# A change to a kernel

A Trainium2 kernel in raw Bass. Each change is traced through the code before it is run; then its result is given, and at the end why.

## The inputs

The reference program's inputs, by name, type and shape:

~~~text
x: float32 [32, 512, 640]
ctx_2048: float32 [32, 77, 1024]
L0_xattn_to_q_w: float32 [640, 640]
L0_xattn_to_k_w: float32 [1024, 640]
L0_xattn_to_v_w: float32 [1024, 640]
L0_xattn_to_k_object_w: float32 [1024, 640]
L0_xattn_to_v_object_w: float32 [1024, 640]
L0_xattn_to_k_others_w: float32 [1024, 640]
L0_xattn_to_v_others_w: float32 [1024, 640]
L0_xattn_to_k_ip_w: float32 [1024, 640]
L0_xattn_to_v_ip_w: float32 [1024, 640]
L0_xattn_to_out_w: float32 [640, 640]
L0_xattn_to_out_b: float32 [640]
~~~

## The kernel

This version passes the check below.

~~~python
import concourse.bass as bass
from concourse import mybir
from contextlib import ExitStack
F32, F32R = mybir.dt.float32, mybir.dt.float32r
ALU = mybir.AluOpType
ACT = mybir.ActivationFunctionType
AX = mybir.AxisListType
B, S, C = 32, 512, 640
N_TXT, CA = 77, 1024
HD = 32
P = 128
CC = C // P
KC = CA // P
QT = S // P
HG = P // HD
GK = HG * N_TXT
SQ = 32
KB = -(-N_TXT // SQ)
ROW = (HG - 1) * N_TXT + KB * SQ + 1
CQ = C // (P // SQ)
CK = CA // (P // SQ)
SCALE = HD ** -0.5
TOK = B * N_TXT
HALF = C // 2
DMA = 16
TB = 256
BLOCKS = -(-TOK // TB)
LAST = TOK - (BLOCKS - 1) * TB
WSLOTS = 8
BANKS = 8
OUTS = 4
CTILES = TB // P
def orders(*steps):
    return [[(word[0], int(word[1:] or 0)) for word in step.split()] for step in steps]
TENSOR = orders("S Q0 Q1 Q2 Q3 Q4 P3 V",
                "S Q0 Q1 Q2 Q3 Q4 P4 V",
                "S Q0 Q1 Q2 Q3 Q4 O0 V",
                "S Q0 Q1 Q2 Q3 Q4 O1 V",
                "S O2 Q0 Q1 Q2 Q3 Q4 V")
SCALAR = orders("S0 S1 S2 S3 D3 V",
                "S0 S1 S2 S3 V",
                "S0 S1 S2 S3 V",
                "S0 S1 S2 S3 E0 X0 X1 X2 X3 X4 V",
                "S0 S1 S2 S3 E1 E2 V")
VECTOR = orders("M W Z0 R0 Q R1 T0 Z1 R2 T1 R3 T2 Z2 T3 P3",
                "M W Z3 R0 Q R1 T0 Y0 R2 T1 R3 T2 Y1 T3 P4",
                "M W Z4 R0 Q R1 T0 Y2 R2 T1 R3 T2 Y3 T3 O0",
                "M W Y4 R0 Q R1 T0 R2 T1 R3 T2 T3 X0 X1 O1",
                "M X2 X3 X4 W R0 R1 T0 O2 R2 T1 Q R3 T2 T3")
POOL = orders(*["N0 N1 N2 N3"] * CC)
XT = 3
def tokens_of(j):
    return LAST if j == BLOCKS - 1 else TB
def cross_attention(nc, x, ctx, wq, wk, wv, wo, bias, out):
    k_scratch = nc.dram_tensor("k_scratch", (C, TOK), F32, kind="Internal").ap()
    v_scratch = nc.dram_tensor("v_scratch", (TOK, C), F32, kind="Internal").ap()
    p_scratch = nc.dram_tensor("p_scratch", (2, KB, P, HG * P), F32, kind="Internal").ap()
    with ExitStack() as stack:
        def sbuf(name, shape, dtype=F32):
            return stack.enter_context(nc.sbuf_tensor(name, shape, dtype))
        kept = {
            "x_raw": sbuf("x_raw", [P, 2, S // SQ, CQ]),
            "wq": sbuf("wq_split", [P, 2, CC, C], F32R),
            "wo": sbuf("wo_split", [P, 2, CC, C], F32R),
        }
        x_loaded = stack.enter_context(nc.semaphore("x_loaded"))
        x_v = x.rearrange("b (n q) (i c) -> b i q n c", q=SQ, i=P // SQ)
        out_v = out.rearrange("b (n q) (i c) -> b i q n c", q=SQ, i=P // SQ)
        project_context(nc, ctx, wq, wk, wv, wo, kept, k_scratch, v_scratch, x_v, x_loaded)
        attend(nc, x_v, bias, out_v, kept, k_scratch, v_scratch, p_scratch, x_loaded)
def project_context(nc, ctx, wq, wk, wv, wo, kept, k_scratch, v_scratch, x_v, x_loaded):
    with ExitStack() as stack:
        def sbuf(name, shape, dtype=F32):
            return stack.enter_context(nc.sbuf_tensor(name, shape, dtype))
        def sem(name):
            return stack.enter_context(nc.semaphore(name))
        I = P // SQ
        wq_s, wo_s = kept["wq"], kept["wo"]
        stage = kept["x_raw"][:, :, :, :].rearrange("p a n c -> p (a n c)").rearrange("p (w c) -> p w c", c=C)
        wk_s = sbuf("wk_split", [P, 2, KC, C], F32R)
        wv_s = sbuf("wv_split", [P, 2, KC, C], F32R)
        ctx_raw = sbuf("ctx_raw", [P, 2, TB // SQ, CK])
        ctx_turned = sbuf("ctx_turned", [P, 2, 2, TB])
        ctx_t = [sbuf(f"ctx_t{i}", [P, 2, KC, TB], F32R) for i in range(2)]
        kv_out = sbuf("kv_out", [P, OUTS, HALF])
        bank = [stack.enter_context(nc.psum_tensor(f"p1_bank{i}", [P, 512], F32)) for i in range(BANKS)]
        LOADS = ([(wk, k, 2) for k in range(0, KC, 2)] + [(wv, k, 2) for k in range(0, KC, 2)]
                 + [(wq, 0, 2), (wq, 2, 2), (wq, 4, 1)] + [(wo, 0, 2), (wo, 2, 2), (wo, 4, 1)])
        CHUNKS = [(load, dram, k0 + k) for load, (dram, k0, count) in enumerate(LOADS) for k in range(count)]
        WK, WV, WQ, WO = (range(a, b) for a, b in
                          ((0, KC), (KC, 2 * KC), (2 * KC, 2 * KC + CC), (2 * KC + CC, 2 * KC + 2 * CC)))
        SPLIT_INTO = [wk_s] * KC + [wv_s] * KC + [wq_s] * CC + [wo_s] * CC
        def staged(n):
            chunk = stage[:, n % WSLOTS, :]
            return chunk.rearrange("p (i k s) -> p k i s", i=I, s=SQ) if n in WO else chunk
        def split_part(n, part):
            chunk = SPLIT_INTO[n][:, part, CHUNKS[n][2], :]
            return chunk.rearrange("p (k i s) -> p k i s", i=I, s=SQ) if n in WO else chunk
        w_loaded = [sem(f"w_loaded{i}") for i in range(len(LOADS))]
        w_high, w_split = sem("w_high"), sem("w_split")
        first_loaded = [sem(f"first_loaded{i}") for i in range(2)]
        c_loaded = [sem(f"c_loaded{i}") for i in range(2)]
        t_turned, t_high, t_split = sem("t_turned"), sem("t_high"), sem("t_split")
        unit_done, unit_copied = sem("unit_done"), sem("unit_copied")
        unit_stored = [sem(f"unit_stored{i}") for i in range(OUTS)]
        ctx_v = ctx.rearrange("(n q) (i c) -> i q n c", q=SQ, i=I)
        TU = KC // 2
        VU = CTILES * 2
        def v_units(j):
            return [(t0, min(P, tokens_of(j) - t0), hf) for t0 in range(0, tokens_of(j), P) for hf in range(2)]
        def first_unit(kind, j):
            if j < 2:
                return CC * j if kind == "K" else 2 * CC + VU * j
            return (CC + VU) * j + (CC if kind == "V" else 0)
        block = stack.enter_context(nc.Block())
        @block.sync
        def _(sp):
            def load_block(j):
                if j >= 2:
                    sp.wait_ge(t_turned, TU * (j - 1))
                n0, n1 = j * TB // SQ, (j * TB + tokens_of(j)) // SQ
                for i in range(I):
                    sp.dma_start(ctx_raw[i * SQ:(i + 1) * SQ, j % 2, 0:n1 - n0, :], ctx_v[i][:, n0:n1, :])\
                      .then_inc(c_loaded[j % 2], DMA)
            def load_weights(which):
                for load in which:
                    dram, k0, count = LOADS[load]
                    n = CHUNKS.index((load, dram, k0))
                    if n + count > WSLOTS:
                        sp.wait_ge(w_split, n + count - WSLOTS)
                    w0 = n % WSLOTS
                    if dram is wo:
                        for w in range(count):
                            sp.dma_start(stage[:, (n + w) % WSLOTS, :], wo[(k0 + w) * P:(k0 + w + 1) * P, :])\
                              .then_inc(w_loaded[load], DMA)
                    else:
                        rows = dram.rearrange("(i k s) c -> i s k c", i=I, s=SQ)
                        for i in range(I):
                            sp.dma_start(stage[i * SQ:(i + 1) * SQ, w0:w0 + count, :], rows[i][:, k0:k0 + count, :])\
                              .then_inc(w_loaded[load], DMA)
            def load_first_half(half):
                c0 = half * CK // 2
                for i in range(I):
                    sp.dma_start(ctx_raw[i * SQ:(i + 1) * SQ, 0, :, c0:c0 + CK // 2],
                                 ctx_v[i][:, 0:TB // SQ, c0:c0 + CK // 2]).then_inc(first_loaded[half], DMA)
            load_first_half(0)
            load_weights(range(0, 2))
            load_first_half(1)
            load_weights(range(2, 4))
            load_block(1)
            load_weights(range(4, 8))
            load_block(2)
            load_weights(range(8, 11))
            load_block(3)
            load_weights(range(11, 14))
            load_block(4)
            sp.wait_ge(w_split, len(CHUNKS))
            for i in range(I):
                sp.dma_start(kept["x_raw"][i * SQ:(i + 1) * SQ, 0, :, :], x_v[0][i]).then_inc(x_loaded, DMA)
            for j in range(5, BLOCKS):
                load_block(j)
        @block.gpsimd
        def _(pool):
            def store_keys(j):
                tokens = tokens_of(j)
                for m in range(CC):
                    n = first_unit("K", j) + m
                    pool.wait_ge(unit_copied, n + 1)
                    pool.dma_start(k_scratch[m * P:(m + 1) * P, bass.ds(j * TB, tokens)],
                                   kv_out[:, n % OUTS, 0:tokens]).then_inc(unit_stored[n % OUTS], DMA)
            def store_values(j):
                for u, (t0, rows, hf) in enumerate(v_units(j)):
                    n = first_unit("V", j) + u
                    pool.wait_ge(unit_copied, n + 1)
                    pool.dma_start(v_scratch[bass.ds(j * TB + t0, rows), hf * HALF:(hf + 1) * HALF],
                                   kv_out[0:rows, n % OUTS, :]).then_inc(unit_stored[n % OUTS], DMA)
            store_keys(0)
            store_keys(1)
            store_values(0)
            store_values(1)
            for j in range(2, BLOCKS):
                store_keys(j)
                store_values(j)
            for i in range(OUTS):
                pool.wait_ge(unit_stored[i], DMA * len(range(i, (CC + VU) * BLOCKS, OUTS)))
        @block.scalar
        def _(act):
            def split_weights(which):
                for n in which:
                    load, dram, _ = CHUNKS[n]
                    act.wait_ge(w_loaded[load], DMA * (LOADS[load][2] if dram is wo else I))
                    nc.scalar.activation(split_part(n, 0), staged(n),
                                         ACT.Copy).then_inc(w_high, 1)
            def context_high(j, u):
                tokens = tokens_of(j)
                if j >= 2:
                    act.wait_ge(unit_done, first_unit("V", j - 2) + VU)
                act.wait_ge(t_turned, TU * j + u + 1)
                nc.scalar.activation(ctx_t[j % 2][:, 0, 2 * u:2 * u + 2, 0:tokens],
                                     ctx_turned[:, u % 2, :, 0:tokens], ACT.Copy).then_inc(t_high, 1)
            def keys_out(j, m):
                n, tokens = first_unit("K", j) + m, tokens_of(j)
                act.wait_ge(unit_done, n + 1)
                if n >= OUTS:
                    act.wait_ge(unit_stored[n % OUTS], DMA * (n // OUTS))
                nc.scalar.activation(kv_out[:, n % OUTS, 0:tokens], bank[n % BANKS][:, 0:tokens],
                                     ACT.Copy, scale=SCALE).then_inc(unit_copied, 1)
            def values_out(j):
                for u, (_, rows, _) in enumerate(v_units(j)):
                    n = first_unit("V", j) + u
                    act.wait_ge(unit_done, n + 1)
                    act.wait_ge(unit_stored[n % OUTS], DMA * (n // OUTS))
                    nc.scalar.activation(kv_out[0:rows, n % OUTS, :], bank[n % BANKS][0:rows, 0:HALF],
                                         ACT.Copy).then_inc(unit_copied, 1)
            for u in range(TU):
                context_high(0, u)
                split_weights(WK[2 * u:2 * u + 2])
            for u in range(TU):
                context_high(1, u)
            for m in range(CC - 1):
                keys_out(0, m)
            split_weights(WV[0:4])
            keys_out(0, CC - 1)
            split_weights(WV[4:8])
            for m in range(CC):
                keys_out(1, m)
            values_out(0)
            for u in range(TU):
                context_high(2, u)
            values_out(1)
            for j in range(2, BLOCKS):
                for m in range(CC):
                    keys_out(j, m)
                    if m < TU and j < BLOCKS - 1:
                        context_high(j + 1, m)
                    if j == 2:
                        split_weights(WQ[m:m + 1])
                    if j == 3:
                        split_weights(WO[m:m + 1])
                values_out(j)
        @block.vector
        def _(dve):
            def split_weights(which):
                for n in which:
                    dve.wait_ge(w_high, n + 1)
                    nc.vector.tensor_tensor(split_part(n, 1), staged(n), split_part(n, 0).bitcast(F32),
                                            ALU.subtract).then_inc(w_split, 1)
            def turn_context(j, u):
                n = tokens_of(j) // SQ
                if j == 0 and u % (TU // 2) == 0:
                    dve.wait_ge(first_loaded[u // (TU // 2)], DMA * I)
                if j > 0 and u == 0:
                    dve.wait_ge(c_loaded[j % 2], DMA * I * ((j + 1) // 2))
                if TU * j + u >= 2:
                    dve.wait_ge(t_split, TU * j + u - 1)
                blocks_in = ctx_raw[:, j % 2, 0:n, 2 * u * SQ:2 * (u + 1) * SQ]
                nc.vector.transpose(ctx_turned[:, u % 2, :, 0:n * SQ].rearrange("p k (n q) -> p k n q", q=SQ),
                                    blocks_in.rearrange("p n (k q) -> p k n q", q=SQ)).then_inc(t_turned, 1)
            def context_low(j, u):
                tokens = tokens_of(j)
                dve.wait_ge(t_high, TU * j + u + 1)
                nc.vector.tensor_tensor(ctx_t[j % 2][:, 1, 2 * u:2 * u + 2, 0:tokens],
                                        ctx_turned[:, u % 2, :, 0:tokens],
                                        ctx_t[j % 2][:, 0, 2 * u:2 * u + 2, 0:tokens].bitcast(F32),
                                        ALU.subtract).then_inc(t_split, 1)
            def next_context(j):
                turn_context(j, 0)
                for u in range(TU):
                    if u + 1 < TU:
                        turn_context(j, u + 1)
                    context_low(j, u)
            for u in range(TU):
                turn_context(0, u)
                context_low(0, u)
                split_weights(WK[2 * u:2 * u + 2])
            next_context(1)
            split_weights(WV)
            next_context(2)
            for j in range(2, BLOCKS):
                for m in range(CC):
                    if m < TU and j < BLOCKS - 1:
                        turn_context(j + 1, m)
                        context_low(j + 1, m)
                    if j == 2:
                        split_weights(WQ[m:m + 1])
                    if j == 3:
                        split_weights(WO[m:m + 1])
        @block.tensor
        def _(pe):
            PASSES = ((0, 0), (1, 0), (0, 1))
            def clear_bank(n):
                if n >= BANKS:
                    pe.wait_ge(unit_copied, n - BANKS + 1)
            def keys_part(j, m, k):
                tokens, n = tokens_of(j), first_unit("K", j) + m
                if k == 0:
                    clear_bank(n)
                if m == 0 and k % 2 == 0:
                    pe.wait_ge(t_split, TU * j + k // 2 + 1)
                for i, (a, b) in enumerate(PASSES):
                    last = nc.tensor.matmul(bank[n % BANKS][:, 0:tokens], wk_s[:, a, k, m * P:(m + 1) * P],
                                            ctx_t[j % 2][:, b, k, 0:tokens], start=k == 0 and i == 0,
                                            stop=k == KC - 1 and i == 2)
                if k == KC - 1:
                    last.then_inc(unit_done, 1)
            def keys(j):
                for m in range(CC):
                    for k in range(KC):
                        keys_part(j, m, k)
            def values(j):
                units = v_units(j)
                if j == 0:
                    pe.wait_ge(w_split, WV[-1] + 1)
                for u, (t0, rows, hf) in enumerate(units):
                    n = first_unit("V", j) + u
                    clear_bank(n)
                    for k in range(KC):
                        for i, (a, b) in enumerate(PASSES):
                            last = nc.tensor.matmul(bank[n % BANKS][0:rows, 0:HALF],
                                                    ctx_t[j % 2][:, a, k, t0:t0 + rows],
                                                    wv_s[:, b, k, hf * HALF:(hf + 1) * HALF],
                                                    start=k == 0 and i == 0, stop=k == KC - 1 and i == 2)
                    last.then_inc(unit_done, 1)
            for k in range(KC):
                pe.wait_ge(w_split, k + 1)
                for m in range(CC):
                    keys_part(0, m, k)
            keys(1)
            values(0)
            values(1)
            for j in range(2, BLOCKS):
                keys(j)
                values(j)
def attend(nc, x_v, bias, out_v, kept, k_scratch, v_scratch, p_scratch, x_loaded):
    with ExitStack() as stack:
        def sbuf(name, shape, dtype=F32):
            return stack.enter_context(nc.sbuf_tensor(name, shape, dtype))
        def sem(name):
            return stack.enter_context(nc.semaphore(name))
        x_raw, wq_s, wo_s = kept["x_raw"], kept["wq"], kept["wo"]
        x_blocks = x_raw[:, 0, :, :]
        x_turned = [x_raw[:, 1, :, :].rearrange("p n c -> p (n c)").rearrange("p (c s) -> p c s", s=S)]
        x_turned += [sbuf(f"x_turned{i}", [P, CC, S]) for i in range(1, XT)]
        out_blocks = sbuf("out_blocks", [P, S // SQ, CQ])
        x_t = sbuf("x_t", [P, 2, CC, S], F32R)
        o_t = [sbuf(f"o_t{i}", [P, 2, CC, S], F32R) for i in range(2)]
        q_t = [sbuf(f"q_t{i}", [P, S]) for i in range(2)]
        turned = [sbuf(f"turned{i}", [P, KB, HG, QT, SQ]) for i in range(2)]
        probs_t = [sbuf(f"probs_t{i}", [N_TXT, P // SQ, HG, P]) for i in range(2)]
        v_sb = sbuf("v_sb", [N_TXT, CC, P])
        probs = sbuf("probs", [P, QT, ROW])
        negmax = sbuf("negmax", [P, 2, QT, HG])
        sums = sbuf("sums", [P, 2, QT, HG])
        rsum = sbuf("rsum", [P, 2, QT, HG])
        k_sb = [sbuf(f"k_sb{i}", [P, CC, N_TXT]) for i in range(2)]
        bias_t = sbuf("bias_t", [P, CC])
        bank = [stack.enter_context(nc.psum_tensor(f"p2_bank{i}", [P, 512], F32)) for i in range(4)]
        s_bank = stack.enter_context(nc.psum_tensor("p2_scores", [P, HG, 512], F32))
        q_bank, pv_bank, fill_bank = bank[0], bank[1], bank[2:4]
        bias_loaded = sem("bias_loaded")
        k_loaded = [sem(f"k_loaded{i}") for i in range(2)]
        v_loaded = [sem(f"v_loaded{i}") for i in range(CC)]
        scores_clear, s_done, max_ready, exp_done = sem("scores_clear"), sem("s_done"), sem("max_ready"), sem("exp_done")
        rsum_ready, probs_ready = sem("rsum_ready"), sem("probs_ready")
        probs_zero, probs_turned, pv_done = sem("probs_zero"), sem("probs_turned"), sem("pv_done")
        probs_written = [sem(f"probs_written{i}") for i in range(2)]
        probs_read = [sem(f"probs_read{i}") for i in range(2)]
        q_done, q_ready = sem("q_done"), sem("q_ready")
        ot_high, ot_ready = sem("ot_high"), sem("ot_ready")
        xt_turned, xt_high, xt_ready = sem("xt_turned"), sem("xt_high"), sem("xt_ready")
        out_done, out_added, out_turned, out_stored = (sem("out_done"), sem("out_added"), sem("out_turned"),
                                                       sem("out_stored"))
        def heads_of(t):
            return probs[:, t, 0:GK].rearrange("p (h k) -> p h k", k=N_TXT)
        def tiles_of(columns):
            return columns.rearrange("p (t i q) -> p t i q", t=QT, q=SQ)
        def rows_of(columns):
            return columns.rearrange("p (i t q) -> p t i q", t=QT, q=SQ)
        def squares_of(t):
            whole = probs[:, t, :]
            return bass.AP(whole.tensor, whole.offset, [whole.ap[0], [N_TXT, HG], [SQ, KB], [1, SQ]])
        TILES = CC * QT
        def batches(body):
            for b in range(B):
                body(b, b % 2, min(b, 2), b == B - 1)
        def steps(order, b, parity, age, last):
            for g in range(CC):
                for kind, k in order[g]:
                    left_out = (kind == "O" and age == 0 or kind in "PZ" and age < 2 or kind in "XY" and last
                                or kind == "V" and age == 0 and g < 2 or kind == "W" and age == 0 and g < 3
                                or kind == "Q" and last and g == CC - 1)
                    if not left_out:
                        yield g, (parity + g) % 2, kind, k
        def before(b, g, parity, lag):
            return (b, g - lag, parity) if g >= lag else (b - 1, CC - lag + g, 1 - parity)
        def after(b, g):
            return (b, g + 1) if g < CC - 1 else (b + 1, 0)
        block = stack.enter_context(nc.Block())
        @block.sync
        def _(sp):
            def load_k(b, parity):
                sp.dma_start(k_sb[parity][:, :, :],
                             k_scratch[:, bass.ds(b * N_TXT, N_TXT)].rearrange("(g p) t -> p g t", p=P))\
                  .then_inc(k_loaded[parity], DMA)
            def load_v(b, g):
                sp.dma_start(v_sb[:, g, :], v_scratch[bass.ds(b * N_TXT, N_TXT), g * P:(g + 1) * P])\
                  .then_inc(v_loaded[g], DMA)
            def store_out(b, i):
                sp.wait_ge(out_turned, CC * (b + 1))
                sp.dma_start(out_v[b][i], out_blocks[i * SQ:(i + 1) * SQ, :, :]).then_inc(out_stored, DMA)
            def write_probs(n, slot):
                sp.wait_ge(probs_turned, QT * (n + 1))
                sp.dma_start(p_scratch[slot].rearrange("k p c -> p k c"),
                             turned[slot][:, :, :, :, :].rearrange("p k h t q -> p k (h t q)"))\
                  .then_inc(probs_written[slot], DMA)
            def read_probs(n, slot):
                sp.wait_ge(probs_written[slot], DMA // 2 * (n - slot) + DMA)
                for k in range(KB):
                    rows = min(SQ, N_TXT - k * SQ)
                    sp.dma_start(probs_t[slot][k * SQ:k * SQ + rows, :, :, :].rearrange("p i h c -> p i (h c)"),
                                 p_scratch[slot, k].rearrange("(i p) c -> p i c", p=SQ)[0:rows])\
                      .then_inc(probs_read[slot], DMA)
            for i in range(P // SQ):
                sp.dma_start(bias_t[i * SQ:(i + 1) * SQ, :], bias.rearrange("(i k s) -> i s k", i=P // SQ, s=SQ)[i],
                             allow_slow_non_contiguous=True)\
                  .then_inc(bias_loaded, DMA)
            load_k(0, 0)
            for g in range(CC):
                load_v(0, g)
            def body(b, parity, age, last):
                for g in range(CC):
                    n, slot = CC * b + g, (parity + g) % 2
                    if n > 2:
                        sp.wait_ge(pv_done, n - 2)
                        if n + 2 < CC * B:
                            load_v(*divmod(n + 2, CC))
                    if not (age == 0 and g == 0):
                        read_probs(n - 1, 1 - slot)
                    if g in (2, 3) and age > 1:
                        store_out(b - 2, 2 * g - 4)
                        store_out(b - 2, 2 * g - 3)
                    if g == 0 and not last:
                        if age > 0:
                            sp.wait_ge(s_done, CC * b)
                        load_k(b + 1, 1 - parity)
                    write_probs(n, slot)
            batches(body)
            sp.wait_ge(pv_done, CC * B - 2)
            read_probs(CC * B - 1, (CC * B - 1) % 2)
            for b in (B - 2, B - 1):
                for i in range(P // SQ):
                    store_out(b, i)
            sp.wait_ge(out_stored, DMA * (P // SQ) * B)
        @block.gpsimd
        def _(pool):
            nc.gpsimd.memset(probs[:, :, GK:ROW], 0.0).then_inc(probs_zero, 1)
            def normalise(b, g, slot, t):
                pool.wait_ge(rsum_ready, TILES * b + QT * g + t + 1)
                nc.gpsimd.tensor_tensor(heads_of(t), heads_of(t),
                                        rsum[:, slot, t, :].unsqueeze(2).to_broadcast([P, HG, N_TXT]),
                                        ALU.mult).then_inc(probs_ready, 1)
            def body(b, parity, age, last):
                for g, slot, kind, k in steps(POOL, b, parity, age, last):
                    normalise(b, g, slot, k)
            batches(body)
        @block.scalar
        def _(act):
            def load_x(b, i):
                act.wait_ge(xt_turned, CC * b)
                act.dma_start(x_blocks[i * SQ:(i + 1) * SQ, :, :], x_v[b][i]).then_inc(x_loaded, DMA)
            def exps(b, g, slot, t):
                if t == 0:
                    act.wait_ge(max_ready, CC * b + g + 1)
                if not (isinstance(b, int) and CC * b + g == 0):
                    act.wait_ge(probs_turned, TILES * b + QT * (g - 1) + t + 1)
                for h in range(HG):
                    last = nc.scalar.activation(heads_of(t)[:, h, :], s_bank[:, h, t * N_TXT:(t + 1) * N_TXT],
                                                ACT.Exp, bias=negmax[:, slot, t, h:h + 1],
                                                accum_out=sums[:, slot, t, h:h + 1])
                last.then_inc(exp_done, 1)
            def ot_high_part(b, g, parity):
                act.wait_ge(pv_done, CC * b + g + 1)
                nc.scalar.activation(o_t[parity][:, 0, g, :], pv_bank[:, :], ACT.Copy).then_inc(ot_high, 1)
            def xt_high_part(b, c):
                act.wait_ge(xt_turned, CC * b + c + 1)
                if not (isinstance(b, int) and b == 0):
                    act.wait_ge(q_done, CC * b)
                nc.scalar.activation(x_t[:, 0, c, :], x_turned[b % XT][:, c, :], ACT.Copy).then_inc(xt_high, 1)
            for c in range(CC):
                xt_high_part(0, c)
            for i in range(P // SQ):
                load_x(1, i)
            def body(b, parity, age, last):
                for g, slot, kind, k in steps(SCALAR, b, parity, age, last):
                    if kind == "S":
                        exps(b, g, slot, k)
                    elif kind == "V":
                        ot_high_part(*before(b, g, parity, 2))
                    elif kind == "X":
                        xt_high_part(b + 1, k)
                    elif kind == "D" and 0 < b < B - 1:
                        load_x(b + 1, k)
                    elif kind == "E" and b + 2 < B:
                        load_x(b + 2, k)
            batches(body)
            for g in (CC - 2, CC - 1):
                ot_high_part(B - 1, g, (B - 1) % 2)
        @block.vector
        def _(dve):
            def maxima(b, g, slot):
                dve.wait_ge(s_done, CC * b + g + 1)
                nc.vector.tensor_reduce(negmax[:, slot, :, :],
                                        s_bank[:, :, 0:QT * N_TXT].rearrange("p h (t k) -> p t h k", k=N_TXT),
                                        AX.X, ALU.max, negate=True).then_inc(max_ready, 1)
            def reciprocals(b, g, slot, t):
                dve.wait_ge(exp_done, TILES * b + QT * g + t + 1)
                nc.vector.reciprocal(rsum[:, slot, t, :], sums[:, slot, t, :]).then_inc(rsum_ready, 1)
            def turn_probs(b, g, slot, t):
                n = CC * b + g
                if isinstance(n, int) and n == 0 and t == 0:
                    dve.wait_ge(probs_zero, 1)
                dve.wait_ge(probs_ready, TILES * b + QT * g + t + 1)
                if t == 0 and not (isinstance(n, int) and n < 2):
                    dve.wait_ge(probs_written[slot], DMA // 2 * (n - slot))
                nc.vector.transpose(turned[slot][:, :, :, t, :].rearrange("p k h q -> p h k q"),
                                    squares_of(t)).then_inc(probs_turned, 1)
            def copy_q(n, slot):
                dve.wait_ge(q_done, n + 1)
                if not (isinstance(n, int) and n < 2):
                    dve.wait_ge(s_done, n - 1)
                nc.vector.tensor_copy(tiles_of(q_t[slot][:, :]), rows_of(q_bank[:, :])).then_inc(q_ready, 1)
            def ot_low_part(b, g, parity):
                dve.wait_ge(ot_high, CC * b + g + 1)
                nc.vector.tensor_tensor(o_t[parity][:, 1, g, :], pv_bank[:, :], o_t[parity][:, 0, g, :].bitcast(F32),
                                        ALU.subtract).then_inc(ot_ready, 1)
            def turn_x(b, c):
                if c == 0:
                    dve.wait_ge(x_loaded, DMA * (P // SQ) * (b + 1))
                nc.vector.transpose(x_turned[b % XT][:, c, :].rearrange("p (n q) -> p n q", q=SQ),
                                    x_blocks[:, :, c * SQ:(c + 1) * SQ]).then_inc(xt_turned, 1)
            def xt_low_part(b, c):
                dve.wait_ge(xt_high, CC * b + c + 1)
                nc.vector.tensor_tensor(x_t[:, 1, c, :], x_turned[b % XT][:, c, :], x_t[:, 0, c, :].bitcast(F32),
                                        ALU.subtract).then_inc(xt_ready, 1)
            def add_output(b, k):
                n = CC * b + k
                if n == 0:
                    dve.wait_ge(bias_loaded, DMA * (P // SQ))
                dve.wait_ge(out_done, n + 1)
                tile = x_turned[b % XT][:, k, :]
                nc.vector.scalar_tensor_tensor(tile, fill_bank[n % 2][:, :], bias_t[:, k:k + 1], tile,
                                               ALU.add, ALU.add).then_inc(out_added, 1)
            def turn_output(b, k):
                dve.wait_ge(out_added, CC * b + k + 1)
                if b > 0:
                    dve.wait_ge(out_stored, DMA * (P // SQ) * b)
                nc.vector.transpose(out_blocks[:, :, k * SQ:(k + 1) * SQ],
                                    x_turned[b % XT][:, k, :].rearrange("p (n q) -> p n q", q=SQ))\
                  .then_inc(out_turned, 1)
            for c in range(CC):
                turn_x(0, c)
            for c in range(CC):
                xt_low_part(0, c)
            copy_q(0, 0)
            def body(b, parity, age, last):
                for g, slot, kind, k in steps(VECTOR, b, parity, age, last):
                    if kind == "M":
                        maxima(b, g, slot)
                    elif kind == "R":
                        reciprocals(b, g, slot, k)
                    elif kind == "T":
                        turn_probs(b, g, slot, k)
                    elif kind == "W":
                        ot_low_part(*before(b, g, parity, 3))
                    elif kind == "Q":
                        copy_q(CC * b + g + 1, 1 - slot)
                    elif kind == "X":
                        xt_low_part(b + 1, k)
                    elif kind == "Y":
                        turn_x(b + 1, k)
                    elif kind == "O":
                        add_output(b - 1, k)
                    elif kind == "P":
                        add_output(b - 2, k)
                    elif kind == "Z":
                        turn_output(b - 2, k)
            batches(body)
            ot_low_part(B - 1, CC - 3, (B - 1) % 2)
            for k in range(3):
                turn_output(B - 2, k)
            add_output(B - 2, 3)
            turn_output(B - 2, 3)
            ot_low_part(B - 1, CC - 2, (B - 1) % 2)
            add_output(B - 2, 4)
            turn_output(B - 2, 4)
            ot_low_part(B - 1, CC - 1, (B - 1) % 2)
            for k in range(CC):
                add_output(B - 1, k)
                turn_output(B - 1, k)
        @block.tensor
        def _(pe):
            PASSES = ((0, 0), (1, 0), (0, 1))
            def project_q(b, g, c):
                if g == 0:
                    pe.wait_ge(xt_ready, CC * b + c + 1)
                if c == 0 and not (isinstance(b, int) and CC * b + g == 0):
                    pe.wait_ge(q_ready, CC * b + g)
                for i, (w, a) in enumerate(PASSES):
                    last = nc.tensor.matmul(q_bank[:, :], wq_s[:, w, c, g * P:(g + 1) * P], x_t[:, a, c, :],
                                            start=c == 0 and i == 0, stop=c == CC - 1 and i == 2)
                if c == CC - 1:
                    last.then_inc(q_done, 1)
            def scores(b, g, slot, parity):
                if g == 0:
                    pe.wait_ge(k_loaded[parity], DMA // 2 * (b - parity) + DMA)
                if not (isinstance(b, int) and CC * b + g == 0):
                    pe.wait_ge(exp_done, TILES * b + QT * g)
                pe.wait_ge(q_ready, CC * b + g + 1)
                pe.sem_inc(scores_clear, 1)
                for t in range(QT):
                    for h in range(HG):
                        rows = slice(h * HD, (h + 1) * HD)
                        last = nc.tensor.matmul(s_bank[:, h, t * N_TXT:(t + 1) * N_TXT],
                                                q_t[slot][rows, t * P:(t + 1) * P], k_sb[parity][rows, g, :],
                                                start=True, stop=True)
                last.then_inc(s_done, 1)
            def sum_values(b, g, slot):
                n = CC * b + g
                pe.wait_ge(v_loaded[g], DMA * (b + 1))
                if not (isinstance(b, int) and n == 0):
                    pe.wait_ge(ot_ready, n)
                pe.wait_ge(probs_read[slot], DMA * KB // 2 * (n - slot) + DMA * KB)
                for h in range(HG):
                    last = nc.tensor.matmul(pv_bank[h * HD:(h + 1) * HD, :], v_sb[:, g, h * HD:(h + 1) * HD],
                                            probs_t[slot][:, :, h, :], start=True, stop=True)
                last.then_inc(pv_done, 1)
            def project_out(b, k, parity):
                n = CC * b + k
                if n >= 2:
                    pe.wait_ge(out_added, n - 1)
                for c in range(CC):
                    if k == 0 and c in (0, CC - 1):
                        pe.wait_ge(ot_ready, CC * b + (CC - 1 if c == 0 else CC))
                    for i, (o, w) in enumerate(PASSES):
                        last = nc.tensor.matmul(fill_bank[n % 2][:, :], wo_s[:, w, c, k * P:(k + 1) * P],
                                                o_t[parity][:, o, c, :], start=c == 0 and i == 0,
                                                stop=c == CC - 1 and i == 2)
                last.then_inc(out_done, 1)
            for c in range(CC):
                project_q(0, 0, c)
            def body(b, parity, age, last):
                for g, slot, kind, k in steps(TENSOR, b, parity, age, last):
                    if kind == "S":
                        scores(b, g, slot, parity)
                    elif kind == "Q":
                        project_q(*after(b, g), k)
                    elif kind == "V":
                        sum_values(*before(b, g, parity, 2)[:2], slot)
                    elif kind == "O":
                        project_out(b - 1, k, 1 - parity)
                    elif kind == "P":
                        project_out(b - 2, k, parity)
            batches(body)
            sum_values(B - 1, CC - 2, (CC * B - 2) % 2)
            project_out(B - 2, 3, (B - 2) % 2)
            sum_values(B - 1, CC - 1, (CC * B - 1) % 2)
            project_out(B - 2, 4, (B - 2) % 2)
            for k in range(CC):
                project_out(B - 1, k, (B - 1) % 2)
_INS = ["x", "ctx_2048", "L0_xattn_to_q_w", "L0_xattn_to_k_w", "L0_xattn_to_v_w", "L0_xattn_to_out_w",
        "L0_xattn_to_out_b"]
def kernel(**inputs):
    import numpy as np
    import concourse.bacc as bacc
    from concourse.bass_utils import run_bass_kernel_spmd
    nc = bacc.Bacc("TRN2", target_bir_lowering=False, num_devices=1)
    arrays = {f"in_{n}": np.ascontiguousarray(inputs[n]) for n in _INS}
    arrays["in_ctx_2048"] = arrays["in_ctx_2048"].reshape(TOK, CA)
    x, ctx, wq, wk, wv, wo, bias = (
        nc.dram_tensor(f"in_{n}", arrays[f"in_{n}"].shape, F32, kind="ExternalInput").ap() for n in _INS)
    out = nc.dram_tensor("out", (B, S, C), F32, kind="ExternalOutput").ap()
    cross_attention(nc, x, ctx, wq, wk, wv, wo, bias, out)
    r = run_bass_kernel_spmd(nc, [arrays], core_ids=[0])
    return r.results[0]["out"]
~~~

## The check

Each version is built for the chip and then run in the instruction-level simulator with its race detector on. The run must end, and the outputs must be finite and agree with the reference within bounds. A version can fail by a data race, a semaphore race, a deadlock, NaN or inf, wrong values, a read of memory that it has not written, or a refusal by the build. The simulator fills memory that was never written with NaN and refuses most reads of bytes that still belong to an earlier tile. The race detector takes semaphore waits and drains, with what follows from them, as order. Queue order serves between TensorE's matmuls and transposes, except in the row-tile case below; on another engine it does not order a compute instruction's write after an earlier compute instruction's read, whatever the distance. It also counts as data races, when nothing orders them, two engines on one PSUM bank and 32-partition quadrant, reads included; two matmuls from different row tiles of one tiling mode into one bank and quadrant; and two Pool instructions in which different Q7 cores both read or both write the same 16 partitions, the cores being counted from each operand's start partition. A wait on an engine's compute instruction covers its earlier compute instructions. Most reads of SBUF or PSUM bytes last written under another tensor's name are refused, padding included.

## Change 1, to the kernel above

~~~diff
--- before.py
+++ after.py
@@ -41,7 +41,7 @@
                 "S0 S1 S2 S3 V",
                 "S0 S1 S2 S3 V",
                 "S0 S1 S2 S3 E0 X0 X1 X2 X3 X4 V",
-                "S0 S1 S2 S3 E1 E2 V")
+                "S0 S1 S2 S3 E1 E2 H V")
 VECTOR = orders("M W Z0 R0 Q R1 T0 Z1 R2 T1 R3 T2 Z2 T3 P3",
                 "M W Z3 R0 Q R1 T0 Y0 R2 T1 R3 T2 Y1 T3 P4",
                 "M W Z4 R0 Q R1 T0 Y2 R2 T1 R3 T2 Y3 T3 O0",
@@ -365,7 +365,7 @@
         probs_zero, probs_turned, pv_done = sem("probs_zero"), sem("probs_turned"), sem("pv_done")
         probs_written = [sem(f"probs_written{i}") for i in range(2)]
         probs_read = [sem(f"probs_read{i}") for i in range(2)]
-        q_done, q_ready = sem("q_done"), sem("q_ready")
+        q_done, q_ready, q_half = sem("q_done"), sem("q_ready"), sem("q_half")
         ot_high, ot_ready = sem("ot_high"), sem("ot_ready")
         xt_turned, xt_high, xt_ready = sem("xt_turned"), sem("xt_high"), sem("xt_ready")
         out_done, out_added, out_turned, out_stored = (sem("out_done"), sem("out_added"), sem("out_turned"),
@@ -386,7 +386,7 @@
         def steps(order, b, parity, age, last):
             for g in range(CC):
                 for kind, k in order[g]:
-                    left_out = (kind == "O" and age == 0 or kind in "PZ" and age < 2 or kind in "XY" and last
+                    left_out = (kind == "O" and age == 0 or kind in "PZ" and age < 2 or kind in "XYH" and last
                                 or kind == "V" and age == 0 and g < 2 or kind == "W" and age == 0 and g < 3
                                 or kind == "Q" and last and g == CC - 1)
                     if not left_out:
@@ -478,6 +478,10 @@
                                                 ACT.Exp, bias=negmax[:, slot, t, h:h + 1],
                                                 accum_out=sums[:, slot, t, h:h + 1])
                 last.then_inc(exp_done, 1)
+            def copy_half_q(b):
+                act.wait_ge(q_done, CC * b + 1)
+                nc.scalar.activation(tiles_of(q_t[b % 2][:, :])[:, QT // 2:], rows_of(q_bank[:, :])[:, QT // 2:],
+                                     ACT.Copy).then_inc(q_half, 1)
             def ot_high_part(b, g, parity):
                 act.wait_ge(pv_done, CC * b + g + 1)
                 nc.scalar.activation(o_t[parity][:, 0, g, :], pv_bank[:, :], ACT.Copy).then_inc(ot_high, 1)
@@ -498,6 +502,8 @@
                         ot_high_part(*before(b, g, parity, 2))
                     elif kind == "X":
                         xt_high_part(b + 1, k)
+                    elif kind == "H":
+                        copy_half_q(b + 1)
                     elif kind == "D" and 0 < b < B - 1:
                         load_x(b + 1, k)
                     elif kind == "E" and b + 2 < B:
@@ -528,7 +534,9 @@
                 dve.wait_ge(q_done, n + 1)
                 if not (isinstance(n, int) and n < 2):
                     dve.wait_ge(s_done, n - 1)
-                nc.vector.tensor_copy(tiles_of(q_t[slot][:, :]), rows_of(q_bank[:, :])).then_inc(q_ready, 1)
+                tiles = slice(0, QT // 2 if n % CC == 0 and n > 0 else QT)
+                nc.vector.tensor_copy(tiles_of(q_t[slot][:, :])[:, tiles],
+                                      rows_of(q_bank[:, :])[:, tiles]).then_inc(q_ready, 1)
             def ot_low_part(b, g, parity):
                 dve.wait_ge(ot_high, CC * b + g + 1)
                 nc.vector.tensor_tensor(o_t[parity][:, 1, g, :], pv_bank[:, :], o_t[parity][:, 0, g, :].bitcast(F32),
@@ -616,6 +624,8 @@
                 if not (isinstance(b, int) and CC * b + g == 0):
                     pe.wait_ge(exp_done, TILES * b + QT * g)
                 pe.wait_ge(q_ready, CC * b + g + 1)
+                if g == 0 and b > 0:
+                    pe.wait_ge(q_half, b)
                 pe.sem_inc(scores_clear, 1)
                 for t in range(QT):
                     for h in range(HG):
~~~

### Trace

1. The diff, hunk by hunk.
- `SCALAR` row g=4: a new step `H` between `E2` and `V`, on the scalar queue.
- Semaphores: a new `q_half`.
- `steps`: `kind in "XY" and last` becomes `"XYH"`, so `H` is left out in the last batch.
- New `copy_half_q(b)`: waits on `q_done`, reads half of `q_bank` (PSUM, `bank[0]`), writes half of `q_t[b % 2]`, increments `q_half`.
- Scalar body: dispatches `H` to `copy_half_q(b + 1)`.
- `copy_q`: where `n % CC == 0 and n > 0`, only tiles 0 and 1 are copied, else all four.
- `scores`: for g=0 and b>0, a wait `q_half >= b`.

2. Parsing and operand shapes. `orders` turns `H` into `("H", 0)` through `int(word[1:] or 0)`. `tiles_of` gives [128, 4, 4, 32]; the slice `[:, QT // 2:]` gives [128, 2, 4, 32]. `rows_of` splits the columns as (i t q) with strides 128, 32 and 1, and its slice is [128, 2, 4, 32] as well. The two shapes agree. ScalarE may read PSUM and write SBUF, and all partitions are reached through dim 0. The operands are fp32. These are legal.

3. Do the two halves cover `q_t`? The vector part takes t = 0, 1, columns 0 to 255 of `q_t`. The scalar part takes t = 2, 3, columns 256 to 511. Slots: in batch b at g=4 the vector call is `copy_q(CC * b + 5, 1 - slot)` with slot = (b + 4) % 2 = b % 2, so it writes `q_t[(b+1) % 2]`. The scalar call has argument b+1 and writes the same tile. For n=0, `n > 0` is false and the initial `copy_q(0, 0)` copies all four tiles. For n=5, 10, ..., 155 each half has a writer. In the last batch both `Q` at g=4 and `H` are left out, so there is no n=160. Coverage closes.

4. Does the reader wait for both halves? `scores(b, 0)` waits `q_ready >= CC * b + 1` and `q_half >= b`. At b=1 these are 6 and 1. The first `H` runs in batch 0 and brings `q_half` to 1. At b=31 the wait is 31, and batches 0 to 30 supply 31 increments. Only the scalar queue increments `q_half`, so no different increment can meet the wait. The semaphore is sound.

5. May `H` overwrite `q_t[(b+1) % 2]` while `scores` still reads it? Its former user is n-2 = CC*b+3. `copy_q` guards that with `s_done >= n - 1`, and `copy_half_q` has no such line. However, `exps` at g=4, t=0, earlier on the scalar queue, waits `max_ready >= CC*b + 5`. `maxima` for that group waited `s_done >= CC*b + 5`, later than the CC*b+4 required. The scalar sequencer passed that wait before issuing `H`, so the write is ordered after the matmuls that read the tile.

6. May the tensor engine overwrite `q_bank` while `H` still reads it? The next writer after unit n=5 is `project_q(1, 1, 0)`, in batch 1 at g=0. Its own wait is `q_ready >= CC*1 + 1 = 6`, which covers the vector half only. The `TENSOR` row for g=0 starts with `S`, and `scores(1, 0)` on the same queue has already waited `q_half >= 1`. That closes the overwrite. The read after the write is closed by `q_done >= CC*(b+1) + 1`, which at b=0 is 6, the sixth projection.

7. Can the new waits make a cycle? At batch 0, g=4, `H` needs `q_done` 6, from `Q4` in the `TENSOR` row "S O2 Q0 Q1 Q2 Q3 Q4 V". `O2` is left out at age 0. `S` needs `exp_done` 16, which the scalar queue supplies in groups 0 to 3. `project_q(1, 0, 0)` needs `q_ready >= 5`, from the vector `Q` at g=3, and `xt_ready` up to 10, from `X0` and `X1` at g=3 and `X2` to `X4` at the front of g=4. The scalar `X` steps stand in g=3, before `H`. None of those requires anything after `H` on the scalar queue. For b=1, `O2` needs `out_added` 1, from `O0` in the vector's g=2. The wait closes without a cycle.

8. Who else touches `q_bank` while `H` reads it? The vector copy for the same n reads the same bank. Its only direct waits are `q_done >= n + 1` and `s_done >= n - 1`. At b=0 the vector waits `q_done >= 6` and the scalar waits `q_done >= 6`, so one matmul's increment releases both. The halves have different columns but the same 128 partitions, hence all four quadrants of the one bank `p2_bank0`. The Trainium skill's PSUM page states that two engines on one bank and quadrant at once collide, ScalarE-read with VectorE-read included, even at disjoint columns.

9. Does anything order the two reads indirectly? Consider vector `Q` before `H`. The vector row is "M X2 X3 X4 W R0 R1 T0 O2 R2 T1 Q R3 T2 T3". Only instructions after `Q` or waits on `q_ready` could carry its completion. On the scalar queue before `H` stand `S0` to `S3`, which wait `max_ready >= 5` and `probs_turned` up to 16 at batch 0. Those are the turns of group 3, made before `Q` of group 4. `E1` and `E2` call `load_x(2, ...)`, which waits `xt_turned >= 10`, set in group 2. The `q_done` increment comes from matmuls that wait only on `q_ready >= 5`, the preceding copy. Nothing carries `Q` of n=5 to `H`.

10. The other direction, `H` before `Q`: the vector queue up to `Q` waits on `xt_high`, `ot_high`, `exp_done` through `R2` and `probs_ready` through `T1`. At batch 0, `W` takes group 1, whose `ot_high` came from `V` in the scalar's g=3. `exp_done` 19 comes from `S2`, ahead of `H`. `q_half` is never waited on by the vector engine. So neither order exists. A conflict remains in every batch 0 to 30, first at b=0, g=4.

11. The writes of the two copies into `q_t` are to disjoint columns, so SBUF gives no further conflict. The `V` step after `H` reads `pv_bank`, a different bank, and writes `o_t`, so its neighbourhood adds nothing.

12. Weighing: coverage, slots, counts and waits for `q_t` close. The single fault is the pair of reads of `q_bank` by ScalarE and VectorE, both released by one `q_done` value with no order between them. The detector counts two engines on one bank and quadrant, reads included, so the fault does not depend on the values or on the timing of completion. The expected failure is a data race at the first batch boundary.

Verdict before the run: it fails with a data race (chance of passing: 4 in 100).

### Result

The version failed with a data race.

~~~text
PsumBankConflict: PSUM bank conflict (core 0): DVE READ(p2_bank0) and the earlier Activation READ(p2_bank0) both use PSUM bank 0, partitions 0-31, and nothing orders them: the earlier instruction is Activation instruction #256 and engine DVE is only synchronized with Activation instructions through #249.
Prior Instruction I-6352 : ACT Activation wait:S[q_done]>=6 out=[dt.float32@q_t1_set+256:[[512, 128], [1, 256]]] in=[dt.float32@p2_bank0_set+64:[[512, 128], [32, 2], [128, 4], [1, 32]], 0, 1, 0] func=ActivationFunctionType.Copy  update:S[q_half]++1
Current Instruction I-10809 : DVE TensorCopy wait:S[s_done]>=4 out=[dt.float32@q_t1_set:[[512, 128], [1, 256]]] in=[dt.float32@p2_bank0_set:[[512, 128], [32, 2], [128, 4], [1, 32]]]  update:S[q_ready]++1
~~~

## Trying a fix

Steps 8 to 10 found this fault: DVE `TensorCopy` I-10809 and `Activation` #256 (I-6352) both read `p2_bank0`, released by `q_done` 6, while DVE is synchronized only through #249. An order is needed; `copy_half_q` can wait on `q_ready`, which the vector copy already increments.

~~~diff
--- before.py
+++ after.py
@@ -481,4 +481,5 @@
             def copy_half_q(b):
                 act.wait_ge(q_done, CC * b + 1)
+                act.wait_ge(q_ready, CC * b + 1)
                 nc.scalar.activation(tiles_of(q_t[b % 2][:, :])[:, QT // 2:], rows_of(q_bank[:, :])[:, QT // 2:],
                                      ACT.Copy).then_inc(q_half, 1)
~~~

`q_ready` reaches `CC * b + 1` when the vector copy of that unit completes, so the scalar read follows it at every boundary. Later `q_ready` increments follow the tensor engine's `q_half` wait. The new risk is a cycle, but vector steps before `Q` in g=4 need `S0` to `S2` and the `V` of g=3, all ahead of `H`. The count includes the initial `copy_q(0, 0)`, and both tile halves keep their writers, so a pass is very likely. Chance of passing: 95 in 100.

The patched version passed the check.

The run confirms that the added `q_ready` wait removes the conflict in every batch without a deadlock; the patched version was not run on a chip. The patch cures the fault and keeps both engines' halves, but gives up their overlap at each batch boundary. The earlier `q_done` wait in `copy_half_q` is now implied. A wait on `q_half` before the vector copy would be another place to mend; no run tested it.

## Why change 1 failed

The deciding rule is that two engines must be ordered by PSUM bank and 32-partition quadrant, reads included. The check gives it, as does the Trainium skill's PSUM page. Before the change, VectorE alone read `q_bank`, between the `q_done` and `q_ready` waits.

A run on a chip could go wrong when the two reads overlap: that page measured such overlaps raising `PSUM_COLLISION`, with wrong data read. This kernel on a chip: not run.

The trace in hindsight. The forecast was right, and steps 8 to 10 decided it.

Step 9 holds two false statements. It says `xt_turned >= 10` is "set in group 2"; the first five turns come from the prologue, `Y0` to `Y3` make nine by group 2, and the tenth is `Y4` in group 3. It also says the matmuls "wait only on `q_ready >= 5`"; `project_q` at g = 0 also waits `xt_ready`, here 6 to 10. Both still precede `Q` in the vector order, so the finding stands. Step 7 is loose as well: `project_q(1, 0, 0)` itself needs only `xt_ready` 6, and the 10 belongs to the call with c = 4; its finding of no cycle is unaffected.

The patched version bears out steps 8 to 10: an order between the two reads was all that was missing. No step rested on left-out lines.

To carry over. When two engines access one PSUM bank, as the halves of a split copy do, check that something orders the accesses wherever they share a 32-partition quadrant, reads included, since disjoint columns and a shared producer wait do not separate them.
